# A change to a kernel

A Trainium2 kernel in raw Bass for eight cores. Each change is traced through the code before it is run; then its result is given, and at the end why.

## The inputs

The reference program's inputs, by name, type and shape, before any split over the cores:

~~~text
x: float32 [4, 256, 256]
ctx_1024: float32 [4, 256, 128]
fside_BxSx2_0: float32 [4, 256, 2]
L0_xattn_Wq: float32 [128, 128]
L0_xattn_bq: float32 [128]
L0_xattn_Wk: float32 [128, 128]
L0_xattn_bk: float32 [128]
L0_ffn_gate_weight: float32 [8, 256]
L0_ffn_gate_up_weights: float32 [8, 352, 256]
L0_ffn_down_weights: float32 [8, 256, 176]
L0_ffn_shared_gate_up: float32 [704, 256]
L0_ffn_shared_down: float32 [256, 352]
L1_xattn_Wq: float32 [256, 256]
L1_xattn_Wkv: float32 [128, 512]
L1_xattn_Wout: float32 [256, 256]
L1_xattn_bout: float32 [256]
L1_ffn_gate_w: float32 [256, 8]
L1_ffn_w1: float32 [8, 256, 128]
L1_ffn_b1: float32 [8, 128]
L1_ffn_w2: float32 [8, 128, 256]
L1_ffn_b2: float32 [8, 256]
L1_ffn_shared_w1: float32 [256, 256]
L1_ffn_shared_b1: float32 [256]
L1_ffn_shared_w2: float32 [256, 256]
L1_ffn_shared_b2: float32 [256]
~~~

## The kernel

This version passes the check below. Parts that the changes do not touch are left out, as marked.

~~~python
from contextlib import ExitStack
import concourse.bass as bass
from concourse import mybir
CORES = 8
P = 128
B, S, D = 4, 256, 256
C = 128
KT = S // P
DC = D // P
E = 8
R = E + 1
F0, FS0 = 176, 352
F1, FS1 = 128, 256
N0, N1 = E * F0 + FS0, E * F1 + FS1
NC0, NC1 = -(-N0 // P), N1 // P
SLAB = 3 * P
SLABS = [(lo, min(SLAB, N0 - lo)) for lo in range(0, N0, SLAB)]
H, HD = 32, 8
HALF = HD // 2
SLOT = 32
# ... lines 21 to 27 stand in the diff
ROUND = 12582912.0
PI_BELOW = 3.1415925
GUESS = float(0x5f3759df + (1 << 30) - (1 << 22))
LOWEST, LOWER = -3.0e38, -3.3e38
F32, F16, I32 = mybir.dt.float32, mybir.dt.float16, mybir.dt.int32
ALU = mybir.AluOpType
ACT = mybir.ActivationFunctionType
X = mybir.AxisListType.X
def columns(*parts):
    at, to = {}, 0
# ... lines 38 to 42 left out
TOK, TOK_W = columns(("x", D), ("ident", P), ("pos", 3 * HD), ("freq", 3 * HD), ("phase", 3 * HD),
                     ("gate0", DC * E), ("gate1", DC * E))
ATT, ATT_W = columns(("wkv", 2 * D), ("wq", DC * D), ("wout", DC * D), ("b1T", NC1))
# ... lines 46 to 50 left out
def xattn_moe_kernel(nc, ctx_in, tok_in, att_in, hid0_in, down0_in, w1_in, w2_in, b2_in, bout_in, out):
    with ExitStack() as ctx:
        def sb(name, *shape, dt=F32):
            return ctx.enter_context(nc.sbuf_tensor(name, list(shape), dt))
        def sem(name):
            return ctx.enter_context(nc.semaphore(name))
        bank = ctx.enter_context(nc.psum_tensor("bank", [P, 8, 512], F32))
        ctx_s, tok_s, att_s = sb("ctx_s", P, CTX_W), sb("tok_s", P, TOK_W), sb("att_s", P, ATT_W)
        ctxT, wqT, wkT, bq, bk = (ctx_s[:, CTX[n]] for n in ("ctxT", "wqT", "wkT", "bq", "bk"))
        x, ident, pos, freq, phase = (tok_s[:, TOK[n]] for n in ("x", "ident", "pos", "freq", "phase"))
        gate_w = [tok_s[:, TOK[n]].rearrange("p (k e) -> p k e", k=DC) for n in ("gate0", "gate1")]
        wkv, b1T = att_s[:, ATT["wkv"]], att_s[:, ATT["b1T"]]
        wq, wout = (att_s[:, ATT[n]].rearrange("p (k d) -> p k d", k=DC) for n in ("wq", "wout"))
        hid0_s = sb("hid0_s", P, 2 * DC * N0)
        hid0_h, hid0_l = (sb(n, P, 2 * DC * N0, dt=F16) for n in ("hid0_h", "hid0_l"))
        down0_s = sb("down0_s", P, NC0, D)
        w1_h, w1_l = (sb(n, P, DC, N1, dt=F16) for n in ("w1_h", "w1_l"))
# ... lines 68 to 74 stand in the diff
        norms = "abqc"
        stats, mv, nhalf, newton, rstd, xn, xnT = ({s: sb(f"{n}_{s}", P, w) for s in norms} for n, w in
                                    (("stats", 6), ("mv", 2), ("nhalf", 1), ("newton", 1), ("rstd", 1), ("xn", D), ("xnT", D)))
        xnT_h, xnT_l = ({s: sb(f"{n}_{s}", P, D, dt=F16) for s in "bc"} for n in ("xnT_h", "xnT_l"))
        start, factor = sb("start", P, 1), {s: sb(f"factor_{s}", P, 1) for s in "bc"}
        half_factor, factor2 = sb("half_factor", P, 1), sb("factor2", P, 1)
        guess = {s: sb(f"guess_{s}", P, 1, dt=I32) for s in norms}
        lg, top8, top2, rest, picked, gate_f, comb = ([sb(f"{n}{i}", P, w) for i in range(2)] for n, w in
# ... lines 83 to 88 stand in the diff
        nmax0, sum0, rec0 = sb("nmax0", P, KT), sb("sum0", P, KT), sb("rec0", P, KT)
        att, attT = sb("att", P, KT, S), sb("attT", P, KT, S)
        half, both, act0 = (sb(n, P, 2, SLAB) for n in ("half", "both", "act0"))
        act0T = sb("act0T", P, NC0, P)
        ang, turns, trig = (sb(n, P, 3 * HD) for n in ("ang", "turns", "trig"))
        k_s = sb("k_s", P, KT, D)
# ... lines 95 to 100 left out
        WRING = 4
        weights_of, results_of = WRING * 2 * KT * P, G * P
        late_h, late_l = hid0_h[:].bitcast(F32), hid0_l[:].bitcast(F32)
        wT = late_h[:, 0:weights_of].rearrange("p (i j t q) -> p i j t q", i=WRING, j=2, t=KT)
        oT = late_h[:, weights_of:weights_of + results_of].rearrange("p (g q) -> p g q", q=P)
        orec = sb("orec", P, H)
        attn, attnT, y = (late_l[:, 2 * NC1 * P + i * D:2 * NC1 * P + (i + 1) * D] for i in range(3))
# ... lines 108 to 115 stand in the diff
        slab_loaded = [sem(f"slab_loaded{i}") for i in range(len(SLABS))]
        down0_loaded, w1_loaded, w2_loaded, b2_loaded, bout_loaded = (
            sem(n) for n in ("down0_loaded", "w1_loaded", "w2_loaded", "b2_loaded", "bout_loaded"))
        out_stored = sem("out_stored")
        slots_set, ident16_ready, stir_set = sem("slots_set"), sem("ident16_ready"), sem("stir_set")
        dve_step, pool_step = sem("dve_step"), sem("pool_step")
        xn_ready, xnT_psum, xnT_ready = ({s: sem(f"{n}_{s}") for s in norms}
                                         for n in ("xn_ready", "xnT_psum", "xnT_ready"))
        xnT_high, xnT_low = ({s: sem(f"{n}_{s}") for s in "bc"} for n in ("xnT_high", "xnT_low"))
        hid0_high, hid0_low = ([sem(f"{n}{i}") for i in range(len(SLABS))] for n in ("hid0_high", "hid0_low"))
        w_high, w1_low, w2_low, zero_set = sem("w_high"), sem("w1_low"), sem("w2_low"), sem("zero_set")
# ... lines 127 to 133 stand in the diff
        attT_ready = [sem(f"attT_ready{k}") for k in range(KT)]
        hid0_psum, half_ready, act0_ready, act0T_psum, act0T_ready, y0_psum, xb_ready = (
            sem(n) for n in ("hid0_psum", "half_ready", "act0_ready", "act0T_psum", "act0T_ready", "y0_psum",
                             "xb_ready"))
        ang_ready, trig_ready = sem("ang_ready"), sem("trig_ready")
        k_psum, v_psum, k_ready, v_ready, ka_ready, kaT_psum, kaT_ready = (
            sem(n) for n in ("k_psum", "v_psum", "k_ready", "v_ready", "ka_ready", "kaT_psum", "kaT_ready"))
        kz_ready = [sem(f"kz_ready{k}") for k in range(3)]
        q1_psum, rstd_q_ready, q_ready, qT1_psum, qT1_ready, nat_psum, nmax_ready = (
            sem(n) for n in ("q1_psum", "rstd_q_ready", "q_ready", "qT1_psum", "qT1_ready", "nat_psum", "nmax_ready"))
        qa_ready = [sem(f"qa_ready{k}") for k in range(3)]
        qmT_psum, qmT_ready, lgT_psum, w_ready = (sem(n) for n in ("qmT_psum", "qmT_ready", "lgT_psum", "w_ready"))
        o_psum, oback_psum, attn_ready = (sem(n) for n in ("o_psum", "oback_psum", "attn_ready"))
# ... lines 147 to 155 stand in the diff
        XM = bank[:, 1, 0:D]
        XNT = {s: [bank[:, k, 0:P] for k in ks] for s, ks in (("a", (4, 7)), ("b", (7, 3)), ("q", (2, 0)), ("c", (5, 7)))}
        GATE = [bank[:, 7, 0:E], bank[:, 4, 0:E]]
# ... lines 159 to 165 stand in the diff
            (range(0, G // 4), 6, 7), (range(G // 4, G // 2), 4, 5), (range(G // 2, G), 1, 6))]
        Q_HEADS = [slice(HG * groups[0], HG * (groups[-1] + 1)) for groups, *_ in QUERIES]
        QM_T = bank[:, 7].bitcast(F16)[:, 0:P]
# ... lines 169 to 175 stand in the diff
            return bank[:, 2 * (s % 2) + 1, 0:SLABS[s][1]]
        def act0T_place(s):
            return bank[:, 4 + s % 2, 0:SLAB].rearrange("p (c t) -> p c t", t=P)
        def natural_place(g):
# ... lines 180 to 193 stand in the diff
            nc.tensor.matmul(to, ah, bh, start=first, stop=False)
            nc.tensor.matmul(to, ah, bl, start=False, stop=False)
            return nc.tensor.matmul(to, al, bh, start=False, stop=last)
        def rotate(engine, link, n, src, factor, angles, heads, dst, high_also, ready):
            cols, pairs = slice(heads.start * HD, heads.stop * HD), 2 * (heads.stop - heads.start)
            co, si, to = (a[:, n, cols] for a in (turn_cos, turn_sin, turned))
# ... lines 200 to 207 left out
            cp, sp, tp = (a.rearrange("p (h i a) -> p h i a", i=2, a=HALF) for a in (co, si, to))
# ... lines 209 to 215 left out
            engine.tensor_tensor(parts[:, :, 3 - high_also], whole, parts[:, :, 0], ALU.subtract).then_inc(ready, 1)
        LOW_BY_DVE = ((3, 1), (4, 1))
        PIECES0 = [(s, k) for s in range(len(SLABS)) for k in range(DC)]
        def piece0(s, k):
            lo, n = SLABS[s]
# ... lines 221 to 223 left out
        def _(sp):
            sp.dma_start(ctx_s[:], ctx_in).then_inc(ctx_loaded, 16)
            sp.dma_start(tok_s[:], tok_in).then_inc(tok_loaded, 16)
            sp.dma_start(att_s[:], att_in).then_inc(att_loaded, 16)
            for i, (lo, n) in enumerate(SLABS):
                part = slice(2 * DC * lo, 2 * DC * (lo + n))
                sp.dma_start(hid0_s[:, part], hid0_in[:, part]).then_inc(slab_loaded[i], 16)
            full = N0 // P
            sp.dma_start(down0_s[:, 0:full], down0_in[0:full * P].rearrange("(k p) n -> p k n", p=P)).then_inc(down0_loaded, 16)
            sp.dma_start(down0_s[0:hid0(full), full], down0_in[full * P:N0]).then_inc(down0_loaded, 16)
            sp.dma_start(bout_s[:], bout_in.partition_broadcast(P)).then_inc(bout_loaded, 16)
            sp.dma_start(w1_s[:], w1_in.rearrange("(k p) n -> p k n", p=P)).then_inc(w1_loaded, 16)
            sp.dma_start(w2_s[:], w2_in.rearrange("(k p) n -> p k n", p=P)).then_inc(w2_loaded, 16)
            sp.dma_start(b2_s[:], b2_in).then_inc(b2_loaded, 16)
            sp.wait_ge(slots_set, 2)
            for part, (groups, _) in enumerate(KEYS):
                sp.wait_ge(kaT_ready, part + 1)
                gs = slice(groups[0], groups[-1] + 1)
# ... lines 242 to 248 stand in the diff
        def _(pool):
            g = nc.gpsimd
            steps = [0]
            def link(ins):
                steps[0] += 1
# ... lines 254 to 265 stand in the diff
            g.memset(va[:, :, :, HD + 1:SLOT], 0.0)
            g.memset(va[:, :, :, HD:HD + 1], 1.0).then_inc(slots_set, 1)
            g.memset(kz[:].rearrange("p j g s -> p (j g s)").bitcast(F32), 0.0).then_inc(slots_set, 1)
            for s, k in PIECES0:
                if (s, k) not in LOW_BY_DVE:
                    part = piece0(s, k)
                    pool.wait_ge(hid0_high[s], k + 1)
                    g.tensor_tensor(hid0_l[:, part], hid0_s[:, part], hid0_h[:, part], ALU.subtract).then_inc(hid0_low[s], 1)
# ... lines 274 to 280 left out
            def high_part(n):
                loaded, _, src, high, _ = splits[n]
                pool.wait_ge(loaded, 16)
                g.tensor_tensor(high, src, zero[:].to_broadcast(list(src.shape)), ALU.add).then_inc(w_high, 1)
            def low_part(n):
                _, low, src, high, rest_of = splits[n]
                pool.wait_ge(w_high, n + 1)
                g.tensor_tensor(rest_of, src, high, ALU.subtract).then_inc(low, 1)
            pool.wait_ge(zero_set, 1)
            high_part(0)
            pool.wait_ge(q_ready, 1)
            rotate(g, link, 0, q_s, None, trig[:, 0:HD], Q_HEADS[2], qa, 1, qa_ready[2])
            pool.wait_ge(bout_loaded, 16)
            pool.wait_ge(xb_ready, 1)
            g.tensor_tensor(xb_bout[:], xb[:], bout_s[:], ALU.add).then_inc(base_ready, 1)
            low_part(0)
# ... lines 297 to 303 stand in the diff
        def _(pe):
            mm, tr = nc.tensor.matmul, nc.tensor.transpose
            def stirred(k, times):
                for _ in range(times):
                    mm(bank[:, k, 0:512], stir[:, 0:P], stir[:], start=True, stop=True)
            def turn(s):
# ... lines 310 to 320 stand in the diff
            mm(Q0, wqT, ctxT, start=True, stop=True).then_inc(qk0_psum, 1)
            mm(K0, wkT, ctxT, start=True, stop=True).then_inc(qk0_psum, 1)
            stirred(1, 6)
            pe.wait_ge(q0_ready, 1)
            pe.wait_ge(k0_ready, 1)
            for t in range(KT):
                mm(ENERGY[t], qT0[:, t * P:(t + 1) * P], kT0[:], start=True, stop=True).then_inc(energy_psum, 1)
# ... lines 328 to 333 left out
            pe.wait_ge(xnT_ready["a"], DC)
# ... lines 335 to 343 left out
            def context_values(t):
                mm(V1[:, t], ctxT[:, t * P:(t + 1) * P], wkv[:, D:2 * D], start=True, stop=True).then_inc(v_psum, 1)
            def hidden0(s):
# ... lines 347 to 350 left out
                for w, place in enumerate((gate0_place(s), up0_place(s))):
                    for kind, (rows, weights, weights_ready, rows_ready) in enumerate(kinds):
                        for c in range(DC):
                            if w == 0 and weights_ready is not None:
                                pe.wait_ge(weights_ready, DC)
                            if s == 0 and w == 0 and rows_ready is not None:
                                pe.wait_ge(rows_ready, c + 1)
                            part = weights[:, piece0(s, c)].rearrange("p (w n) -> p w n", w=2)[:, w]
                            last = mm(place, rows["b"][:, c * P:(c + 1) * P], part, start=(kind == 0 and c == 0),
# ... lines 360 to 366 stand in the diff
                if s == 1:
                    pe.wait_ge(k_ready, 1)
                if s >= 2:
                    pe.wait_ge(act0T_ready, s - 1)
                for c in range(-(-n // P)):
                    m = min(P, n - c * P)
                    last = tr(act0T_place(s)[0:m, c], act0[:, s % 2, c * P:c * P + m], ident)
                last.then_inc(act0T_psum, 1)
            def down0(s):
                lo, n = SLABS[s]
# ... lines 377 to 385 left out
            def keys_turn(part):
                groups, place = KEYS[part]
                if part == 0:
                    pe.wait_ge(ka_ready, KT)
                    pe.wait_ge(ident16_ready, 1)
                    pe.wait_ge(comb_ready[0], 1)
# ... lines 392 to 466 left out
            def values(i):
                g, k = i // 2, i % 2
                piece = [n for n, (groups, *_) in enumerate(PIECES) if g in groups][0]
# ... lines 470 to 482 left out
            def back(piece, some):
                groups, _, place = PIECES[piece]
                pe.wait_ge(oT_ready[piece], 1)
# ... lines 486 to 492 left out
            def attn_turn(k):
                pe.wait_ge(attn_ready, (1, len(PIECES))[k])
                tr(ATTN_T[k], attn[:, k * P:(k + 1) * P], ident).then_inc(attnT_psum, 1)
# ... lines 496 to 527 left out
            back(2, PIECES[2][0])
            project(0)
            attn_turn(1)
            project(1)
            def hidden1(n):
                if n == 0:
# ... lines 534 to 541 stand in the diff
                    for k in range(DC):
                        cols, rows = slice(c * P, (c + 1) * P), slice(k * P, (k + 1) * P)
                        last = products(hid1_place(n)[:, i * P:(i + 1) * P], (w1_h[:, k, cols], w1_l[:, k, cols]),
# ... lines 545 to 597 stand in the diff
            def split0(s, k):
                if k == 0:
                    sc.wait_ge(slab_loaded[s], 16)
                copy(hid0_h[:, piece0(s, k)], hid0_s[:, piece0(s, k)]).then_inc(hid0_high[s], 1)
            def turn(s, chunks):
                for c in chunks:
                    sc.wait_ge(xnT_psum[s], c + 1)
                    copy(xnT[s][:, c * P:(c + 1) * P], XNT[s][c]).then_inc(xnT_ready[s], 1)
            sc.wait_ge(slots_set, 1)
            act(spare[:, 1:2], spare[:, 0:1], ACT.Sin)
            sc.wait_ge(tok_loaded, 16)
            copy(ident16[:], ident).then_inc(ident16_ready, 1)
            sc.wait_ge(qk0_psum, 2)
            act(kT0[:], K0, ACT.Identity, bias=bk).then_inc(k0_ready, 1)
            sc.wait_ge(ang_ready, 1)
            act(trig[:], ang[:], ACT.Sin).then_inc(trig_ready, 1)
            act(spare[:, 2:3], spare[:, 0:1], ACT.Exp)
            for t in range(KT):
                sc.wait_ge(nmax0_ready, t + 1)
                act(att[:, t], ENERGY[t], ACT.Exp, bias=nmax0[:, t:t + 1], accum_out=sum0[:, t:t + 1]).then_inc(att_exp, 1)
            turn("a", range(DC))
            split0(0, 0)
            sc.wait_ge(attT_psum, 1)
            copy(attT[:, 0], ATT_T[0]).then_inc(attT_ready[0], 1)
# ... lines 622 to 625 left out
            sc.wait_ge(k_psum, 1)
            copy(k_s[:].rearrange("p t d -> p (t d)"), K1.rearrange("p t d -> p (t d)")).then_inc(k_ready, 1)
            turn_parts("b")
            def take_context_values():
                sc.wait_ge(slots_set, 1)
                sc.wait_ge(v_psum, KT)
# ... lines 632 to 634 left out
            def half0(s):
                sc.wait_ge(hid0_psum, 2 * s + 1)
                if s == 0:
                    sc.wait_ge(half_factor_ready, 1)
                if s >= 2:
                    sc.wait_ge(act0_ready, s - 1)
                act(half[:, s % 2, 0:SLABS[s][1]], gate0_place(s), ACT.Tanh, scale=half_factor[:, 0:1]).then_inc(half_ready, 1)
            def take0(s):
                lo, n = SLABS[s]
                sc.wait_ge(act0T_psum, s + 1)
# ... lines 645 to 649 left out
            def take_keys(part):
                groups, place = KEYS[part]
                sc.wait_ge(kaT_psum, part + 1)
                copy(kaT[:, groups[0]:groups[-1] + 1].rearrange("p g s -> p (g s)"), place).then_inc(kaT_ready, 1)
            split0(2, 1)
            half0(0)
            sc.wait_ge(ntop_ready[0], 1)
            act(gate_f[0][:], lg[0][:], ACT.Exp, bias=ntop[0][:], accum_out=gsum[0][:]).then_inc(gate_done[0], 1)
# ... lines 658 to 675 left out
            sc.wait_ge(rstd_q_ready, 1)
            sc.wait_ge(q1_psum, len(QUERIES))
            act(q_s, QUERIES[2][1], ACT.Identity, scale=rstd["q"][:, 0:1]).then_inc(q_ready, 1)
            def take_queries(k):
                groups, _, place = QUERIES[k]
                sc.wait_ge(qT1_psum, k + 1)
                copy(qT1[:, groups[0]:groups[-1] + 1].rearrange("p g q -> p (g q)"), place).then_inc(qT1_ready, 1)
            def take_max_turn(g):
                sc.wait_ge(qmT_psum, g + 1)
                copy(qmT[:, g], QM_T).then_inc(qmT_ready, 1)
            def weights(i):
                sc.wait_ge(lgT_psum, i + 1)
                if i >= WRING:
                    sc.wait_ge(o_psum, i - WRING + 1)
                act(wT[:, i % WRING].rearrange("p j t q -> p (j t q)"), logits_place(i).rearrange("p j t q -> p (j t q)"),
                    ACT.Exp, scale=SCALE).then_inc(w_ready, 1)
# ... lines 692 to 698 left out
                    take_max_turn(g + 1)
                weights(2 * g + 1)
            groups, place, _ = PIECES[-1]
            sc.wait_ge(o_psum, 2 * G)
            copy(oT[:, groups[0]:groups[-1] + 1].rearrange("p g q -> p (g q)"), place).then_inc(oT_ready[-1], 1)
            for k in range(DC):
# ... lines 705 to 727 stand in the diff
            steps = [0]
            def link(ins):
                steps[0] += 1
                ins.then_inc(dve_step, 1)
                dve.wait_ge(dve_step, steps[0])
            def settle():
                v.memset(spare_v[:], 0.0)
            def moments(s, src):
                link(v.bn_stats(stats[s][:], src))
                settle()
                link(v.bn_aggr(mv[s][:], stats[s][:]))
            def half_variance(s):
                link(v.tensor_scalar(nhalf[s][:], mv[s][:, 1:2], EPS, -0.5, ALU.add, ALU.mult))
            def lessened(s, by):
                link(v.tensor_scalar(nhalf[s][:], nhalf[s][:], by[:, 0:1], by[:, 0:1], ALU.mult, ALU.mult))
            def guess_root(s, to):
                link(v.tensor_scalar(guess[s][:], nhalf[s][:].bitcast(I32), 1, None, ALU.logical_shift_right))
                link(v.tensor_scalar(to[:].bitcast(I32), guess[s][:], -1.0, GUESS, ALU.mult, ALU.add))
            def newton_step(s, to):
                link(v.tensor_scalar(newton[s][:], to[:], to[:, 0:1], nhalf[s][:, 0:1], ALU.mult, ALU.mult))
                link(v.scalar_tensor_tensor(to[:], newton[s][:], 1.5, to[:], ALU.add, ALU.mult))
            def centred(s, src):
                v.tensor_scalar(xn[s][:], src, mv[s][:, 0:1], None, ALU.subtract).then_inc(xn_ready[s], 1)
            def scaled(s, src, by):
                v.tensor_scalar(xn[s][:], src, mv[s][:, 0:1], by[:, 0:1], ALU.subtract, ALU.mult).then_inc(xn_ready[s], 1)
            def turn_low(s):
                for c in range(DC):
                    dve.wait_ge(xnT_high[s], c + 1)
                    cols = slice(c * P, (c + 1) * P)
                    v.tensor_tensor(xnT_l[s][:, cols], XNT[s][c], xnT_h[s][:, cols], ALU.subtract).then_inc(xnT_low[s], 1)
            def split0(s, k):
                part = piece0(s, k)
                dve.wait_ge(hid0_high[s], k + 1)
                v.tensor_tensor(hid0_l[:, part], hid0_s[:, part], hid0_h[:, part], ALU.subtract).then_inc(hid0_low[s], 1)
            def gated(s):
# ... lines 763 to 784 stand in the diff
            link(v.tensor_tensor(ang[:], ang[:], phase, ALU.add))
            link(v.tensor_scalar(turns[:], ang[:], 1.0 / (TWO_PI_HI + TWO_PI_LO), ROUND, ALU.mult, ALU.add))
            link(v.tensor_scalar(turns[:], turns[:], -ROUND, None, ALU.add))
            for part in (TWO_PI_HI, TWO_PI_LO):
                link(v.scalar_tensor_tensor(ang[:], turns[:], -part, ang[:], ALU.mult, ALU.add))
            v.tensor_scalar(ang[:], ang[:], PI_BELOW, -PI_BELOW, ALU.min, ALU.max).then_inc(ang_ready, 1)
            dve.wait_ge(qk0_psum, 1)
            v.tensor_scalar(qT0[:], Q0, bq, None, ALU.add).then_inc(q0_ready, 1)
# ... lines 793 to 797 left out
            for t in range(KT):
                dve.wait_ge(att_exp, t + 1)
                link(v.reciprocal(rec0[:, t:t + 1], sum0[:, t:t + 1]))
                v.tensor_scalar(att[:, t], att[:, t], rec0[:, t:t + 1], None, ALU.mult).then_inc(att_ready, 1)
# ... lines 802 to 811 left out
            half_variance("b")
            lessened("b", rstd["a"])
            guess_root("b", factor["b"])
            newton_step("b", factor["b"])
            turn_low("b")
            for _ in range(2):
# ... lines 818 to 824 stand in the diff
            v.scalar_tensor_tensor(comb[0][:, 0:E], gate_f[0][:], grec_f[:, 0:1], picked[0][:], ALU.mult, ALU.mult).then_inc(comb_ready[0], 1)
            dve.wait_ge(comb_ready[0], 1)
            for s, (lo, n) in enumerate(SLABS):
                if s >= 1:
                    gated(s)
                dve.wait_ge(hid0_psum, 2 * s + 2)
# ... lines 831 to 841 left out
            v.tensor_tensor(xb[:], xa[:], Y0, ALU.add).then_inc(xb_ready, 1)
# ... lines 843 to 854 left out
            def take_values(piece):
                groups, place, _ = PIECES[piece]
                dve.wait_ge(o_psum, 2 * (groups[-1] + 1))
                v.tensor_copy(oT[:, groups[0]:groups[-1] + 1].rearrange("p g q -> p (g q)"), place).then_inc(oT_ready[piece], 1)
            def divide(piece):
                groups, _, place = PIECES[piece]
                hs = slice(HG * groups[0], HG * (groups[-1] + 1))
                slots = place.rearrange("p (h s) -> p h s", s=SLOT)
                dve.wait_ge(oback_psum, piece + 1)
                link(v.reciprocal(orec[:, hs], slots[:, :, HD]))
                v.tensor_tensor(attn[:].rearrange("p (h d) -> p h d", d=HD)[:, hs], slots[:, :, 0:HD],
                                orec[:, hs].unsqueeze(2).to_broadcast([P, HG * len(groups), HD]), ALU.mult).then_inc(attn_ready, 1)
# ... lines 867 to 929 stand in the diff
    from concourse.bass_utils import run_bass_kernel_spmd
    i = {k: np.asarray(a) for k, a in inputs.items()}
    def stacked(experts, shared):
        return np.concatenate([experts.reshape(E * F0, D), shared])
    def by_partition(a):
# ... lines 935 to 958 left out
    def own(core):
        b, rows = core * P // S, slice(core * P % S, core * P % S + P)
# ... lines 961 to 975 left out
    done = run_bass_kernel_spmd(nc, given, core_ids=list(range(CORES))).results
    return np.concatenate([r["out_dram"] for r in done]).reshape(B, S, D)
~~~

## The check

Each version is built for the chip and then run in the instruction-level simulator with its race detector on. The run must end, and the outputs must be finite and agree with the reference within bounds. A version can fail by a data race, a semaphore race, a deadlock, NaN or inf, wrong values, a read of memory that it has not written, or a refusal by the build. The simulator fills memory that was never written with NaN and refuses most reads of bytes that still belong to an earlier tile. The race detector takes semaphore waits and drains, with what follows from them, as order. Queue order serves between TensorE's matmuls and transposes, except in the row-tile case below; on another engine it does not order a compute instruction's write after an earlier compute instruction's read, whatever the distance. It also counts as data races, when nothing orders them, two engines on one PSUM bank and 32-partition quadrant, reads included; two matmuls from different row tiles of one tiling mode into one bank and quadrant; and two Pool instructions in which different Q7 cores both read or both write the same 16 partitions, the cores being counted from each operand's start partition. A wait on an engine's compute instruction covers its earlier compute instructions. Most reads of SBUF or PSUM bytes last written under another tensor's name are refused, padding included.

## Change 1, to the kernel above

~~~diff
--- before.py
+++ after.py
@@ -21,7 +21,6 @@
 MAXROW = 3 * HD
 HG = P // SLOT
 G = H // HG
-YE_PLACES = 4
 SCALE = float(HD) ** -0.5
 EPS = 1e-5
 TWO_PI_HI, TWO_PI_LO = 6.28125, 0.0019353071795864769
@@ -68,7 +67,7 @@
         w2_h, w2_l = (sb(n, P, NC1, D, dt=F16) for n in ("w2_h", "w2_l"))
         w1_s, w2_s = sb("w1_s", P, DC, N1), sb("w2_s", P, NC1, D)
         b2_s, bout_s = sb("b2_s", R, D), sb("bout_s", P, D)
-        zero, ones = sb("zero", P, 1), sb("ones", P, P)
+        zero = sb("zero", P, 1)
         stir = sb("stir", P, 512, dt=F16)
         ident16, spare, spare_v = sb("ident16", P, P, dt=F16), sb("spare", P, 4), sb("spare_v", P, 1)
         xa, xb, xb_bout, xc = (sb(n, P, D) for n in ("xa", "xb", "xb_bout", "xc"))
@@ -83,6 +82,9 @@
                                                   (("lg", E), ("top8", 8), ("top2", 8), ("rest", E), ("picked", E),
                                                    ("gate_f", E), ("comb", R)))
         grec_f = sb("grec_f", P, 1)
+        sum_c, less_c, square_c, eps_c = (sb(n, P, 1) for n in (
+            "sum_c", "less_c", "square_c", "eps_c"))
+        gate_h, gate_l = (sb(n, P, DC, E, dt=F16) for n in ("gate_h", "gate_l"))
         ntop, gsum, grec = ([sb(f"{n}{i}", P, 1) for i in range(2)] for n in ("ntop", "gsum", "grec"))
         combT = sb("combT", R, P)
         qT0, kT0 = sb("qT0", P, S), sb("kT0", P, S)
@@ -108,8 +110,7 @@
         q_s = late_l[:, 2 * NC1 * P + 3 * D:2 * NC1 * P + 3 * D + D // 2]
         attnT = attnT.rearrange("p (k q) -> p k q", k=DC)
         hid1 = late_h[:, 0:NC1 * P].rearrange("p (c t) -> p c t", t=P)
-        y_odd = late_h[:, NC1 * P:NC1 * P + D]
-        diag, row = (late_h[:, weights_of + results_of + i * P:weights_of + results_of + (i + 1) * P] for i in range(2))
+        row = late_h[:, weights_of + results_of:weights_of + results_of + P]
         act1T, act1T_h, act1T_l = (a.rearrange("p (c t) -> p c t", t=P) for a in (
             late_l[:, 0:NC1 * P], hid0_l[:, 2 * NC1 * P:3 * NC1 * P], hid0_l[:, 3 * NC1 * P:4 * NC1 * P]))
         ctx_loaded, tok_loaded, att_loaded = sem("ctx_loaded"), sem("tok_loaded"), sem("att_loaded")
@@ -127,7 +128,8 @@
         gate_psum, ntop_ready, gate_done, comb_ready = (
             [sem(f"{n}{i}") for i in range(2)] for n in ("gate_psum", "ntop_ready", "gate_done", "comb_ready"))
         combT_psum, combT_ready = sem("combT_psum"), sem("combT_ready")
-        shared1_psum, shared1_added = sem("shared1_psum"), sem("shared1_added")
+        sum_ready, square_ready, factor_ready, gate_split, gelu_done, rows_psum, y2_psum = (
+            sem(n) for n in ("sum_ready", "square_ready", "factor_ready", "gate_split", "gelu_done", "rows_psum", "y2_psum"))
         qk0_psum, q0_ready, k0_ready, energy_psum, nmax0_ready, att_exp, att_ready = (
             sem(n) for n in ("qk0_psum", "q0_ready", "k0_ready", "energy_psum", "nmax0_ready", "att_exp", "att_ready"))
         attT_psum, xm_psum, half_factor_ready = sem("attT_psum"), sem("xm_psum"), sem("half_factor_ready")
@@ -147,9 +149,8 @@
         oT_ready = [sem(f"oT_ready{k}") for k in range(3)]
         attnT_psum, attnT_ready, y1_psum, base_ready = (
             sem(n) for n in ("attnT_psum", "attnT_ready", "y1_psum", "base_ready"))
-        ones_set, diag_ready, row_psum, row_ready, hid1_psum, hid1_ready, act1T_ready, act1T_high, act1T_low, ye_psum, y_ready = (
-            sem(n) for n in ("ones_set", "diag_ready", "row_psum", "row_ready", "hid1_psum", "hid1_ready", "act1T_ready", "act1T_high",
-                             "act1T_low", "ye_psum", "y_ready"))
+        row_psum, row_ready, hid1_psum, hid1_ready, act1T_ready, act1T_high, act1T_low, y_ready = (
+            sem(n) for n in ("row_psum", "row_ready", "hid1_psum", "hid1_ready", "act1T_ready", "act1T_high", "act1T_low", "y_ready"))
         Q0, K0 = bank[:, 0, 0:S], bank[:, 3, 0:S]
         ENERGY = [bank[:, 1, 0:S], bank[:, 2, 0:S]]
         ATT_T = [bank[:, 0, 0:S], bank[:, 3, 0:S]]
@@ -159,7 +160,7 @@
         K1, V1 = (bank[:, k].rearrange("p (t d) -> p t d", t=KT) for k in (5, 6))
         Y0, Y1 = bank[:, 6, 0:D], bank[:, 5, 0:D]
         ATTN_T = [bank[:, 7, 0:P], bank[:, 4, 0:P]]
-        COMB_T = bank[0:R, 7, 0:P]
+        COMB_T = bank[0:R, 4, 0:P]
         KEYS = [(groups, bank[:, k].bitcast(F16)[:, 0:len(groups) * S]) for groups, k in (
             (range(0, G // 4), 7), (range(G // 4, G // 2), 5), (range(G // 2, G), 3))]
         QUERIES = [(groups, bank[:, k, 0:len(groups) * HG * HD], bank[:, kT].bitcast(F16)[:, 0:len(groups) * P]) for groups, k, kT in (
@@ -169,7 +170,7 @@
         PIECES = ((range(0, G // 2), bank[:, 6], bank[:, 2]),
                   (range(G // 2, G - 2), bank[:, 0, 0:2 * P], bank[:, 3, 0:2 * P]),
                   (range(G - 2, G), bank[:, 1, 0:2 * P], bank[:, 6, 0:2 * P]))
-        SHARED1 = bank[:, 6, 0:D]
+        Y2 = bank[:, 6, 0:D]
         def gate0_place(s):
             return bank[:, 2 * (s % 2), 0:SLABS[s][1]]
         def up0_place(s):
@@ -180,14 +181,16 @@
             return bank[:, 2 * (g % 2):2 * (g % 2) + 2].rearrange("p k (j s) -> p (k j) s", s=S)
         def logits_place(i):
             return bank[:, 4 + i % 2].rearrange("p (j t q) -> p j t q", j=2, t=KT)
-        PIECES1 = [slice(lo, min(lo + 2, NC1)) for lo in (0, *range(1, NC1, 2))]
-        PIECES1[0] = slice(0, 1)
+        SHARED_PIECES = NC1 - E
+        PIECES1 = [slice(n, n + 1) for n in range(SHARED_PIECES)]
+        PIECES1 += [slice(n, n + 2) for n in range(SHARED_PIECES, NC1 - 2, 2)]
+        PIECES1 += [slice(n, n + 1) for n in range(NC1 - 2, NC1)]
+        LATE = len(PIECES1) - 2
         ROW = bank[:, 3, 0:P]
+        ROWS = bank[:, 2:4].rearrange("p k (e t) -> p (k e) t", t=P)
         def hid1_place(n):
             piece = PIECES1[n]
             return bank[:, (0, 1, 7, 5)[n % 4], 0:(piece.stop - piece.start) * P]
-        def ye_place(e):
-            return bank[:, 2 + e % YE_PLACES, 0:D]
         ORDER1 = list(range(E, NC1)) + list(range(E))
         def products(to, stationary, moving, first, last):
             (ah, al), (bh, bl) = stationary, moving
@@ -242,7 +245,7 @@
                 for j in range(HG):
                     r = slice(SLOT * j, SLOT * (j + 1))
                     sp.dma_start(kz[r, j, gs], kaT[r, gs]).then_inc(kz_ready[part], 16)
-            sp.wait_ge(y_ready, E + 1)
+            sp.wait_ge(y_ready, 1)
             sp.dma_start(out, y[:]).then_inc(out_stored, 16)
             sp.wait_ge(out_stored, 16)
         @block.gpsimd
@@ -254,12 +257,10 @@
                 ins.then_inc(pool_step, 1)
                 pool.wait_ge(pool_step, steps[0])
             g.memset(stir[:], 1.0).then_inc(stir_set, 1)
-            for i in range(2):
-                g.memset(top2[i][:], LOWEST)
+            g.memset(top2[0][:], LOWEST)
             g.memset(spare[:], 0.0)
             g.memset(zero[:], 0.0).then_inc(zero_set, 1)
-            g.memset(ones[:], 1.0).then_inc(ones_set, 1)
-            g.memset(comb[1][:], 1.0)
+            g.memset(comb[1][:], 2.0)
             g.memset(qa[:, :, MAXROW:SLOT], 0.0)
             g.memset(ka[:, :, :, MAXROW + 1:SLOT], 0.0)
             g.memset(ka[:, :, :, MAXROW:MAXROW + 1], 1.0)
@@ -297,7 +298,7 @@
             for n in range(1, len(splits)):
                 high_part(n)
                 low_part(n)
-            for n, piece in enumerate(PIECES1):
+            for n, piece in enumerate(PIECES1[:LATE]):
                 pool.wait_ge(act1T_high, n + 1)
                 g.tensor_tensor(act1T_l[:, piece], act1T[:, piece], act1T_h[:, piece], ALU.subtract).then_inc(act1T_low, 1)
         @block.tensor
@@ -310,11 +311,17 @@
                 pe.wait_ge(xn_ready[s], 1)
                 for c in range(DC):
                     tr(XNT[s][c], xn[s][:, c * P:(c + 1) * P], ident).then_inc(xnT_psum[s], 1)
-            def gate(s, layer):
-                pe.wait_ge(xnT_ready[s], DC)
+            def gate0():
+                pe.wait_ge(xnT_ready["b"], DC)
                 for c in range(DC):
-                    last = mm(GATE[layer], xnT[s][:, c * P:(c + 1) * P], gate_w[layer][:, c], start=(c == 0), stop=(c == DC - 1))
-                last.then_inc(gate_psum[layer], 1)
+                    last = mm(GATE[0], xnT["b"][:, c * P:(c + 1) * P], gate_w[0][:, c], start=(c == 0), stop=(c == DC - 1))
+                last.then_inc(gate_psum[0], 1)
+            def gate1():
+                pe.wait_ge(gate_split, 2)
+                for c in range(DC):
+                    rows = slice(c * P, (c + 1) * P)
+                    last = products(GATE[1], (xnT_h["c"][:, rows], xnT_l["c"][:, rows]), (gate_h[:, c], gate_l[:, c]), c == 0, c == DC - 1)
+                last.then_inc(gate_psum[1], 1)
             pe.wait_ge(stir_set, 1)
             stirred(1, 6)
             pe.wait_ge(ctx_loaded, 16)
@@ -360,7 +367,7 @@
                                       stop=(kind == len(kinds) - 1 and c == DC - 1))
                     last.then_inc(hid0_psum, 1)
                     if s == 0 and w == 0:
-                        gate("b", 0)
+                        gate0()
             def turn0(s):
                 lo, n = SLABS[s]
                 pe.wait_ge(act0_ready, s + 1)
@@ -534,8 +541,6 @@
                     pe.wait_ge(w1_low, DC)
                     pe.wait_ge(xnT_high["c"], DC)
                     pe.wait_ge(xnT_low["c"], DC)
-                if n == 2:
-                    pe.wait_ge(xnT_ready["c"], DC)
                 if n >= 4:
                     pe.wait_ge(hid1_ready, n - 3)
                 for i, c in enumerate(ORDER1[PIECES1[n]]):
@@ -545,53 +550,55 @@
                                         (xnT_h["c"][:, rows], xnT_l["c"][:, rows]), k == 0, k == DC - 1)
                 last.then_inc(hid1_psum, 1)
             def factor_row():
-                pe.wait_ge(ones_set, 1)
-                pe.wait_ge(diag_ready, 1)
-                mm(ROW, ones[:], diag[:], start=True, stop=True).then_inc(row_psum, 1)
-            def down1(i):
-                c = ORDER1[i]
-                if i == 0:
+                pe.wait_ge(factor_ready, 1)
+                tr(ROW, factor["c"][:].to_broadcast([P, P]), ident).then_inc(row_psum, 1)
+            def weight_rows():
+                pe.wait_ge(comb_ready[1], 1)
+                pe.wait_ge(row_ready, 1)
+                for x in range(E):
+                    last = tr(ROWS[:, x], comb[1][:, x:x + 1].to_broadcast([P, P]), ident)
+                last.then_inc(rows_psum, 1)
+                tr(COMB_T, comb[1][:], ident).then_inc(combT_psum, 1)
+            def down1(n):
+                if n == 0:
                     pe.wait_ge(w2_low, 2)
-                for n, piece in enumerate(PIECES1):
-                    if i == piece.start:
-                        pe.wait_ge(act1T_low, n + 1)
-                if c == 1:
-                    pe.wait_ge(row_ready, 1)
-                if YE_PLACES <= c < E:
-                    pe.wait_ge(y_ready, c - YE_PLACES + 1)
-                last = products(SHARED1 if c >= E else ye_place(c), (act1T_h[:, i], act1T_l[:, i]), (w2_h[:, c], w2_l[:, c]),
-                                c <= E, c < E)
-                if c < E:
-                    last.then_inc(ye_psum, 1)
+                pe.wait_ge(act1T_low, n + 1)
+                for i in range(PIECES1[n].start, PIECES1[n].stop):
+                    c = ORDER1[i]
+                    last = products(Y2, (act1T_h[:, i], act1T_l[:, i]), (w2_h[:, c], w2_l[:, c]), i == 0, i == NC1 - 1)
+                if n == len(PIECES1) - 1:
+                    last.then_inc(y2_psum, 1)
+            def biases():
+                pe.wait_ge(b2_loaded, 16)
+                pe.wait_ge(combT_ready, 1)
+                mm(Y2, combT[:], b2_s[:], start=False, stop=False)
             stirred(0, 9)
             turn("c")
             stirred(0, 4)
             hidden1(0)
+            gate1()
+            hidden1(1)
             factor_row()
-            hidden1(1)
             hidden1(2)
-            gate("c", 1)
             hidden1(3)
+            weight_rows()
             hidden1(4)
             down1(0)
             hidden1(5)
             down1(1)
-            for i in range(NC1 - E, NC1):
-                down1(i)
-                if ORDER1[i] == 1:
-                    pe.wait_ge(comb_ready[1], 1)
-                    tr(COMB_T, comb[1][:], ident).then_inc(combT_psum, 1)
-                if ORDER1[i] == E // 2:
-                    pe.wait_ge(b2_loaded, 16)
-                    pe.wait_ge(combT_ready, 1)
-                    mm(SHARED1, combT[:], b2_s[:], start=False, stop=True).then_inc(shared1_psum, 1)
+            hidden1(6)
+            biases()
+            for n in range(SHARED_PIECES, len(PIECES1)):
+                down1(n)
         @block.scalar
         def _(sc):
             act, copy = nc.scalar.activation, nc.scalar.copy
-            def turn_parts(s):
+            def turn_high(s):
                 for c in range(DC):
                     sc.wait_ge(xnT_psum[s], c + 1)
                     copy(xnT_h[s][:, c * P:(c + 1) * P], XNT[s][c]).then_inc(xnT_high[s], 1)
+            def turn_parts(s):
+                turn_high(s)
                 for c in range(DC):
                     sc.wait_ge(xnT_low[s], c + 1)
                     copy(xnT[s][:, c * P:(c + 1) * P], XNT[s][c]).then_inc(xnT_ready[s], 1)
@@ -705,23 +712,38 @@
                 sc.wait_ge(attnT_psum, k + 1)
                 copy(attnT[:, k], ATTN_T[k]).then_inc(attnT_ready, 1)
             act(spare[:, 3:4], spare[:, 0:1], ACT.Gelu)
-            turn_parts("c")
-            def router():
-                sc.wait_ge(ntop_ready[1], 1)
-                act(gate_f[1][:], lg[1][:], ACT.Tanh, bias=ntop[1][:]).then_inc(gate_done[1], 1)
-            for n, piece in enumerate(PIECES1):
-                if n == len(PIECES1) // 2:
-                    router()
-                if n == len(PIECES1) - 1:
-                    sc.wait_ge(combT_psum, 1)
-                    copy(combT[:], COMB_T).then_inc(combT_ready, 1)
+            sc.wait_ge(sum_ready, 1)
+            act(xnT["c"][:], xc[:], ACT.Square, scale=rstd["q"][:, 0:1], bias=less_c[:], accum_out=square_c[:]).then_inc(square_ready, 1)
+            turn_high("c")
+            sc.wait_ge(row_psum, 1)
+            copy(row[:], ROW).then_inc(row_ready, 1)
+            def gelu(n):
                 sc.wait_ge(hid1_ready, n + 1)
-                for i in range(piece.start, piece.stop):
+                to, done = (act1T, act1T_ready) if n < SHARED_PIECES else (hid1, gelu_done)
+                for i in range(PIECES1[n].start, PIECES1[n].stop):
                     c = ORDER1[i]
-                    last = act(act1T[:, i], hid1[:, i], ACT.Gelu, bias=b1T[:, c:c + 1])
-                last.then_inc(act1T_ready, 1)
+                    last = act(to[:, i], hid1[:, i], ACT.Gelu, bias=b1T[:, c:c + 1])
+                last.then_inc(done, 1)
+            def high1(n):
+                piece = PIECES1[n]
                 sc.wait_ge(act1T_ready, n + 1)
                 copy(act1T_h[:, piece], act1T[:, piece]).then_inc(act1T_high, 1)
+            gelu(0)
+            high1(0)
+            sc.wait_ge(ntop_ready[1], 1)
+            act(gate_f[1][:], lg[1][:], ACT.Tanh, bias=ntop[1][:], scale=factor["c"][:, 0:1]).then_inc(gate_done[1], 1)
+            gelu(1)
+            high1(1)
+            gelu(2)
+            sc.wait_ge(combT_psum, 1)
+            nc.scalar.mul(combT[:], COMB_T, 0.5).then_inc(combT_ready, 1)
+            gelu(3)
+            high1(2)
+            gelu(4)
+            high1(3)
+            gelu(5)
+            high1(4)
+            gelu(6)
         @block.vector
         def _(dve):
             v = nc.vector
@@ -763,22 +785,30 @@
                 n = SLABS[s][1]
                 dve.wait_ge(half_ready, s + 1)
                 link(v.scalar_tensor_tensor(both[:, s % 2, 0:n], half[:, s % 2, 0:n], 1.0, gate0_place(s), ALU.add, ALU.mult))
-            def top_two(i, meanwhile):
-                dve.wait_ge(gate_psum[i], 1)
-                link(v.tensor_scalar(lg[i][:], GATE[i], factor["bc"[i]][:, 0:1], None, ALU.mult))
+            def top_two0(meanwhile):
+                dve.wait_ge(gate_psum[0], 1)
+                link(v.tensor_scalar(lg[0][:], GATE[0], factor["b"][:, 0:1], None, ALU.mult))
                 settle()
-                link(v.max(top8[i][:], lg[i][:]))
+                link(v.max(top8[0][:], lg[0][:]))
                 settle()
-                if i == 0:
-                    v.tensor_scalar(ntop[0][:], top8[0][:, 0:1], -1.0, None, ALU.mult).then_inc(ntop_ready[0], 1)
-                else:
-                    link(v.tensor_tensor(gsum[1][:], top8[1][:, 0:1], top8[1][:, 1:2], ALU.add))
-                    v.tensor_scalar(ntop[1][:], gsum[1][:], -0.5, None, ALU.mult).then_inc(ntop_ready[1], 1)
+                v.tensor_scalar(ntop[0][:], top8[0][:, 0:1], -1.0, None, ALU.mult).then_inc(ntop_ready[0], 1)
                 meanwhile()
-                link(v.tensor_copy(top2[i][:, 0:2], top8[i][:, 0:2]))
+                link(v.tensor_copy(top2[0][:, 0:2], top8[0][:, 0:2]))
                 settle()
-                link(v.match_replace(rest[i][:], top2[i][:], lg[i][:], LOWER))
-                link(v.tensor_tensor(picked[i][:], rest[i][:], lg[i][:], ALU.not_equal))
+                link(v.match_replace(rest[0][:], top2[0][:], lg[0][:], LOWER))
+                link(v.tensor_tensor(picked[0][:], rest[0][:], lg[0][:], ALU.not_equal))
+            def top_two1():
+                dve.wait_ge(gate_psum[1], 1)
+                link(v.tensor_copy(lg[1][:], GATE[1]))
+                settle()
+                link(v.max(top8[1][:], lg[1][:]))
+                settle()
+                link(v.tensor_tensor(gsum[1][:], top8[1][:, 0:1], top8[1][:, 1:2], ALU.add))
+                v.tensor_scalar(ntop[1][:], gsum[1][:], -0.5, factor["c"][:, 0:1], ALU.mult, ALU.mult).then_inc(ntop_ready[1], 1)
+                link(v.memset(top8[1][:, 2:8], LOWEST))
+                settle()
+                link(v.match_replace(rest[1][:], top8[1][:], lg[1][:], LOWER))
+                link(v.tensor_tensor(picked[1][:], rest[1][:], lg[1][:], ALU.not_equal))
             dve.wait_ge(slots_set, 1)
             dve.wait_ge(tok_loaded, 16)
             link(v.tensor_tensor(ang[:], pos, freq, ALU.mult))
@@ -818,7 +848,7 @@
                 newton_step("b", factor["b"])
             v.tensor_scalar(half_factor[:], factor["b"][:], 0.5, None, ALU.mult).then_inc(half_factor_ready, 1)
             link(v.tensor_tensor(factor2[:], factor["b"][:], factor["b"][:], ALU.mult))
-            top_two(0, meanwhile=lambda: gated(0))
+            top_two0(meanwhile=lambda: gated(0))
             dve.wait_ge(gate_done[0], 1)
             link(v.reciprocal(grec[0][:], gsum[0][:]))
             link(v.tensor_tensor(grec_f[:], grec[0][:], factor2[:], ALU.mult))
@@ -867,63 +897,73 @@
             for g in range(G):
                 dve.wait_ge(nat_psum, g + 1)
                 v.tensor_reduce(qa[:, HG * g:HG * (g + 1), MAXROW], natural_place(g), X, ALU.max, negate=True).then_inc(nmax_ready, 1)
+            v.tensor_copy(gate_h[:], gate_w[1]).then_inc(gate_split, 1)
+            link(v.tensor_tensor(eps_c[:], rstd["q"][:], rstd["q"][:], ALU.mult))
+            dve.wait_ge(gate_split, 1)
+            v.tensor_tensor(gate_l[:], gate_w[1], gate_h[:], ALU.subtract).then_inc(gate_split, 1)
+            link(v.tensor_scalar(eps_c[:], eps_c[:], -0.5 * EPS, None, ALU.mult))
             for piece in range(len(PIECES) - 1):
                 take_values(piece)
             for piece in range(len(PIECES)):
                 divide(piece)
             dve.wait_ge(base_ready, 1)
             dve.wait_ge(y1_psum, 1)
-            link(v.tensor_tensor(xc[:], xb_bout[:], Y1, ALU.add))
-            moments("c", xc[:])
-            half_variance("c")
-            guess_root("c", start)
-            scaled("c", xc[:], start)
-            lessened("c", start)
-            link(v.tensor_scalar(factor["c"][:], nhalf["c"][:], 1.5, None, ALU.add))
-            newton_step("c", factor["c"])
+            link(v.scalar_tensor_tensor(xc[:], Y1, 1.0, xb_bout[:], ALU.mult, ALU.add, accum_out=sum_c[:]))
+            v.tensor_scalar(less_c[:], sum_c[:], -1.0 / D, rstd["q"][:, 0:1], ALU.mult, ALU.mult).then_inc(sum_ready, 1)
+            dve.wait_ge(sum_ready, 1)
+            v.tensor_scalar(xn["c"][:], xc[:], rstd["q"][:, 0:1], less_c[:, 0:1], ALU.mult, ALU.add).then_inc(xn_ready["c"], 1)
+            dve.wait_ge(square_ready, 1)
+            link(v.tensor_scalar(nhalf["c"][:], square_c[:], -0.5 / D, eps_c[:, 0:1], ALU.mult, ALU.add))
+            guess_root("c", factor["c"])
+            def narrower_step(last):
+                link(v.scalar_tensor_tensor(newton["c"][:], factor["c"][:], nhalf["c"][:, 0:1], factor["c"][:], ALU.mult, ALU.mult))
+                ins = v.scalar_tensor_tensor(factor["c"][:], newton["c"][:], 1.5, factor["c"][:], ALU.add, ALU.mult)
+                if last:
+                    ins.then_inc(factor_ready, 1)
+                    dve.wait_ge(factor_ready, 1)
+                else:
+                    link(ins)
+            narrower_step(False)
             turn_low("c")
-            newton_step("c", factor["c"])
-            v.tensor_scalar(diag[:], ident, factor["c"][:, 0:1], None, ALU.mult).then_inc(diag_ready, 1)
-            dve.wait_ge(row_psum, 1)
-            v.tensor_copy(row[:], ROW).then_inc(row_ready, 1)
-            dve.wait_ge(row_ready, 1)
+            narrower_step(False)
+            narrower_step(True)
+            top_two1()
             def normed(n):
                 piece = PIECES1[n]
                 dve.wait_ge(hid1_psum, n + 1)
                 v.tensor_tensor(hid1[:, piece], hid1_place(n).rearrange("p (c t) -> p c t", t=P),
                                 row[:].unsqueeze(1).to_broadcast([P, piece.stop - piece.start, P]), ALU.mult).then_inc(hid1_ready, 1)
+            def weighted(n):
+                piece = PIECES1[n]
+                rows = ROWS[:, piece.start - SHARED_PIECES:piece.stop - SHARED_PIECES]
+                dve.wait_ge(gelu_done, n - SHARED_PIECES + 1)
+                v.scalar_tensor_tensor(act1T[:, piece], hid1[:, piece], 0.5, rows, ALU.mult, ALU.mult).then_inc(act1T_ready, 1)
+            def split1(n):
+                piece = PIECES1[n]
+                dve.wait_ge(act1T_ready, n + 1)
+                v.tensor_copy(act1T_h[:, piece], act1T[:, piece]).then_inc(act1T_high, 1)
+                dve.wait_ge(act1T_high, n + 1)
+                v.tensor_tensor(act1T_l[:, piece], act1T[:, piece], act1T_h[:, piece], ALU.subtract).then_inc(act1T_low, 1)
+            dve.wait_ge(row_ready, 1)
             normed(0)
             normed(1)
-            normed(2)
-            top_two(1, meanwhile=lambda: normed(3))
-            link(v.tensor_scalar(picked[1][:], picked[1][:], 0.5, None, ALU.mult))
             dve.wait_ge(gate_done[1], 1)
             v.scalar_tensor_tensor(comb[1][:, 0:E], gate_f[1][:], 1.0, picked[1][:], ALU.add, ALU.mult).then_inc(comb_ready[1], 1)
-            def add(e):
-                total = y_odd if e % 2 else y
-                dve.wait_ge(ye_psum, e + 1)
-                if e == 0:
-                    dve.wait_ge(comb_ready[1], 1)
-                if e >= 2:
-                    dve.wait_ge(y_ready, e - 1)
-                if e == 1:
-                    v.tensor_scalar(y_odd[:], ye_place(e), comb[1][:, e:e + 1], None, ALU.mult).then_inc(y_ready, 1)
-                else:
-                    v.scalar_tensor_tensor(total[:], ye_place(e), comb[1][:, e:e + 1], (xc if e == 0 else total)[:],
-                                           ALU.mult, ALU.add).then_inc(y_ready, 1)
+            normed(2)
+            normed(3)
+            dve.wait_ge(rows_psum, 1)
+            weighted(2)
             normed(4)
-            add(0)
+            weighted(3)
             normed(5)
-            add(1)
-            for e in range(2, E - 1):
-                add(e)
-            dve.wait_ge(shared1_psum, 1)
-            dve.wait_ge(y_ready, E - 2)
-            v.tensor_tensor(y_odd[:], y_odd[:], SHARED1, ALU.add).then_inc(shared1_added, 1)
-            dve.wait_ge(shared1_added, 1)
-            add(E - 1)
-            dve.wait_ge(y_ready, E)
-            v.tensor_tensor(y[:], y[:], y_odd[:], ALU.add).then_inc(y_ready, 1)
+            weighted(4)
+            normed(6)
+            weighted(5)
+            split1(5)
+            weighted(6)
+            split1(6)
+            dve.wait_ge(y2_psum, 1)
+            v.tensor_tensor(y[:], xc[:], Y2, ALU.add).then_inc(y_ready, 1)
 def kernel(**inputs):
     import numpy as np
     import concourse.bacc as bacc
~~~

### Trace

1. Hunks, in order.
- `YE_PLACES` and `ones` go. `sum_c`, `less_c`, `square_c`, `eps_c`, `gate_h` and `gate_l` come. `y_odd` and `diag` go, and `row` moves to word 3072 of `late_h`.
- New semaphores come in, and `shared1_*`, `ones_set`, `diag_ready` and `ye_psum` go.
- `COMB_T` moves to bank 4, `Y2` takes bank 6, and `ROWS` takes banks 2 and 3.
- `PIECES1` is recut and `LATE` is added. SP waits for `y_ready` 1. The Pool memsets change, and Pool low parts stop at `LATE`.
- PE gets `gate1`, a transposed `factor_row`, `weight_rows`, a single accumulation and `biases`.
- ACT gets Square, the `row` copy, and `gelu`/`high1` interleaved. DVE gets a new norm, `top_two1`, `weighted` and `split1`.

2. Pieces. N1 = 8·128+256 = 1280, so NC1 = 10 and SHARED_PIECES = 2. PIECES1 is [0:1], [1:2], [2:4], [4:6], [6:8], [8:9], [9:10], which is seven pieces with LATE = 5. ORDER1 is 8, 9, 0..7. `ROWS` holds 8·128 = 1024 columns, exactly two banks. Piece 6 uses rows 7:8, in range.

3. Is `row` inside its buffer? weights_of = 4·2·2·128 = 2048 and results_of = 8·128 = 1024, so `row` is words 3072..3199 of 2·1760 = 3520. ACT writes it after `row_psum`, which follows the PE's earlier reads of `hid0_h`. It fits.

4. New norm. `less_c` = −mean·r with r = `rstd["q"]`. `xn` = (xc−mean)·r. Square sums the same quantity, `eps_c` = −0.5·EPS·r², and `nhalf` = −0.5·r²(var+EPS). Three steps of (f·nhalf·f+1.5)·f refine the guess. The algebra is right for any r. Is r ordered before the DVE reads it for `eps_c`? The preceding loop waits on `nat_psum`. The full count covers the group whose `qa_ready[2]` comes from Pool after `q_ready`, which ACT raises after `rstd_q_ready`; the PE's waits on `qa_ready` are in left-out lines. On that natural reading it is ordered.

5. `xc` is linked before `less_c`, and ACT waits on `sum_ready`. `square_c` is read after `square_ready`. Both ACT operands, `rstd["q"][:, 0:1]` and `less_c`, are [P,1] in SBUF, which the Trainium skill's ScalarE page allows for scale and bias.

6. Gate. `gate_h` is written, `gate_split` 1 is awaited, then `gate_l` takes it to 2, and PE waits for 2. `gate1` follows `hidden1(0)`, which waited for both `xnT_high["c"]` and `xnT_low["c"]`. GATE[1] in bank 4 is read by a linked `tensor_copy`. `COMB_T` reaches bank 4 only after `comb_ready[1]`, later on DVE. No collision.

7. Router. `top8[1][:, 2:8]` is set to LOWEST after the linked max and sum. `top2[1]` loses its memset, but nothing printed reads it now. tanh gets lg·f − 0.5·sum·f, half the distance to the other chosen logit. `comb` = (tanh+1)·picked is halved in `weighted` and in `combT`, and the column of 2.0 becomes 1 for the shared bias. The values agree.

8. Banks. XNT["c"] uses 5 and 7. `turn_low` on chunk c waits for ACT's `xnT_high` c+1, so the two readers take turns. `hidden1(2)` in bank 7 and `hidden1(3)` in bank 5 come after both. `hidden1(4)`, `(5)` and `(6)` wait for `hid1_ready` 1, 2 and 3. `ROW` in bank 3 is overwritten only after `pe.wait_ge(row_ready, 1)`. In Y2, `start` is true only at i = 0 and `biases` uses `start=False`, so the bits stay set.

9. Deadlock? `weight_rows` needs comb, which needs `gate_done[1]`, which needs ACT past `high1(0)` and `ntop_ready[1]`; `gate1` precedes that on PE. `biases` needs `combT_ready`, after `gelu(2)`, which needs normed(2), whose `hidden1(2)` is already issued. `gelu(6)` needs normed(6), placed before `weighted(5)`. No cycle.

10. `act1T_ready`: ACT gives 1 and 2 with gelu(0) and gelu(1). DVE's `weighted(2)` waits for `gelu_done` 1, after both on ACT. Counts 3..7 are DVE's in order. Clean.

11. `act1T_high`: ACT raises it in `high1(0..4)` and DVE in `split1(5)`, `split1(6)`. Can DVE's first increment precede ACT's fifth? ACT issues `high1(3)`, `gelu(5)`, `high1(4)`, `gelu(6)`. `weighted(5)` waits for `gelu_done` 5−2+1 = 4, given by `gelu(5)`. Then `split1(5)` waits for `act1T_ready` 6, given by `weighted(5)`. Nothing there waits for `high1(4)`. With the count at 4, either `high1(4)` or DVE's `tensor_copy` can make it 5.
Pool at n = 4 has `pool.wait_ge(act1T_high, n + 1)`, which is 5. Met by DVE's increment, Pool reads `act1T_h[:, 6:8]` before ACT has written it. The wait does not identify its producer.

12. `act1T_low`: Pool raises it five times, and DVE raises it in `split1(5)` after `act1T_high` 6 and in `split1(6)` after 7. Does DVE wait for Pool anywhere here? From `weighted(5)` on, its waits are `gelu_done`, `act1T_ready` and `act1T_high`, none raised by Pool after its low parts. With Pool having finished only n = 0..3 (count 4), DVE's piece 5 makes 5. `down1(4)` has `pe.wait_ge(act1T_low, n + 1)` = 5, so it may read `act1T_l[:, 6:8]` unwritten. If Pool is at 3, DVE's two increments even meet `down1(4)`. A second instance, independent of ACT's order.

13. Is this different from `hid0_low`, also shared by Pool and DVE? There PE waits `pe.wait_ge(weights_ready, DC)`, the full count for a slab, which no subset of increments can meet. Here the waits stop at intermediate counts while unordered increments exist.

14. Tail. `y2_psum` is raised by `down1(6)`, and PE's count of 7 there needs all. Y2 is read once, then `y_ready` 1 releases SP. Sound apart from steps 11 and 12.

15. Ranking. The arithmetic, banks and space hold. The shared counters `act1T_high` and `act1T_low` leave waits that increments of different engines can meet, on every schedule in the ordering sense. Data races on `act1T_h` and `act1T_l` are the consequence. The expected report is the semaphore race.

Verdict before the run: it fails with a semaphore race (chance of passing: 6 in 100).

### Result

The version failed with a semaphore race.

~~~text
SemaphoreRace: DVE (I-1331) increments semaphore 226:act1T_high from 5 to 6 and is not ordered after Pool (I-176)'s wait for it >= 5, which can be met by Activation (I-1009) (incremented it to 5) and also by this update: on hardware the wait may pass after either.
~~~

## Trying a fix

Step 11 found this, and step 12 its twin on `act1T_low`. I-1331 is `split1(5)`'s copy on DVE, I-176 Pool's wait for piece 4, I-1009 ACT's `high1(4)`. Each waited count needs one producer: `link` serves DVE's copies, `late_low` DVE's low parts.

~~~diff
--- before.py
+++ after.py
@@ -129,4 +129,5 @@
             [sem(f"{n}{i}") for i in range(2)] for n in ("gate_psum", "ntop_ready", "gate_done", "comb_ready"))
         combT_psum, combT_ready = sem("combT_psum"), sem("combT_ready")
+        late_low = sem("late_low")
         sum_ready, square_ready, factor_ready, gate_split, gelu_done, rows_psum, y2_psum = (
             sem(n) for n in ("sum_ready", "square_ready", "factor_ready", "gate_split", "gelu_done", "rows_psum", "y2_psum"))
@@ -563,5 +564,8 @@
                 if n == 0:
                     pe.wait_ge(w2_low, 2)
-                pe.wait_ge(act1T_low, n + 1)
+                if n < LATE:
+                    pe.wait_ge(act1T_low, n + 1)
+                else:
+                    pe.wait_ge(late_low, n - LATE + 1)
                 for i in range(PIECES1[n].start, PIECES1[n].stop):
                     c = ORDER1[i]
@@ -942,7 +946,6 @@
                 piece = PIECES1[n]
                 dve.wait_ge(act1T_ready, n + 1)
-                v.tensor_copy(act1T_h[:, piece], act1T[:, piece]).then_inc(act1T_high, 1)
-                dve.wait_ge(act1T_high, n + 1)
-                v.tensor_tensor(act1T_l[:, piece], act1T[:, piece], act1T_h[:, piece], ALU.subtract).then_inc(act1T_low, 1)
+                link(v.tensor_copy(act1T_h[:, piece], act1T[:, piece]))
+                v.tensor_tensor(act1T_l[:, piece], act1T[:, piece], act1T_h[:, piece], ALU.subtract).then_inc(late_low, 1)
             dve.wait_ge(row_ready, 1)
             normed(0)
~~~

`act1T_high` now counts only ACT's five copies and `act1T_low` only Pool's five low parts. PE takes pieces 5 and 6 by `late_low` 1 and 2, which DVE raises after the linked high copies, so both halves are covered. One semaphore is added to ids near 226, below 256. `act1T_ready` changes producer only in order. The remaining risk is a hidden fault in left-out lines or in the numerical bounds. Chance of passing: 87 in 100.

The patched version passed the check.

The pass shows that separate counts close both places: ACT alone raises `act1T_high` and Pool alone `act1T_low`. It cures the fault and gives up nothing of the change; it was not run on a chip, and neither half was tested alone. "Each waited count needs one producer" is too strict: `act1T_ready` keeps ACT and DVE as producers, because DVE's increments are ordered after ACT's two.

## Why change 1 failed

The rule is that, where every increment is 1 as here, an increment which a wait for at least a count does not mean to count must be ordered after that wait, or after the increments that it does count. Before the change ACT alone made the high copies and Pool alone the low parts of all pieces, so each count rose in piece order.

A chip could be harmed too: Pool could subtract `act1T_h[:, 6:8]` from `act1T[:, 6:8]` before ACT wrote the former. The engines run in parallel and synchronise only through semaphores, by the Trainium skill's architecture page. How often this happens was not measured.

The trace in hindsight. The forecast was right, and step 11 decided it. Its counts recompute: `gelu_done` 4 from `gelu(5)`, `act1T_ready` 6 from `weighted(5)`, Pool's wait at 5.

Step 12's second fault, on `act1T_low`, is in the code (4 + 1 or 3 + 2 makes 5), but the message does not report it; the patched version removes it with `late_low`. Step 10 holds as well: a counter that passes from ACT to DVE in order is safe. Step 4 rested on left-out `qa_ready` waits in PE, and the pass of the patched version shows no fault there in the simulator.

To carry over. When a change moves the last pieces of a pipeline to another engine but keeps the same counting semaphore, check for each intermediate wait whether the new engine's increment can arrive before the old engine's. Unless it is ordered after that wait, or after the increments that the wait counts, give the moved pieces their own semaphore.
